# A change to a kernel

A Trainium2 kernel in Tile for eight cores. Each change is traced through the code before it is run; then its result is given, and at the end why.

## The reference

~~~python
import numpy as np
import jax
import jax.numpy as jnp
def _softmax(x, axis=-1):
    return jax.nn.softmax(x, axis=axis)
def _gelu(x):
    return jax.nn.gelu(x, approximate=True)
def _silu(x):
    return jax.nn.silu(x)
def _sigmoid(x):
    return jax.nn.sigmoid(x)
def _layernorm(x, axis=-1, eps=1e-05):
    m = jnp.mean(x, axis=axis, keepdims=True)
    v = jnp.var(x, axis=axis, keepdims=True)
    return (x - m) / jnp.sqrt(v + eps)
def _scatter_add(tgt, idx, src, axis=0):
    return tgt.at[idx].add(src)
def _segment_sum(src, seg, n):
    return jax.ops.segment_sum(src, seg, n)
kernel_name = 'mk_adaln_d1_jaxref_r4_f8030c'
def setup_float32(seed: int=0):
    np.random.seed(seed)
    _w = jnp.asarray
    def _L0_attn_setup():
        import jax, jax.numpy as jnp
        import numpy as np
        BATCH, SEQ, D_MODEL, D_STATE = (4, 1024, 512, 256)
        key = jax.random.key(0)
        kx, kb, kc = jax.random.split(key, 3)
        x = jax.random.normal(kx, (BATCH, SEQ, D_MODEL), dtype=jnp.float32)
        B = jax.random.normal(kb, (D_STATE, D_MODEL), dtype=jnp.float32) * 0.01
        C = jax.random.normal(kc, (D_MODEL, D_STATE), dtype=jnp.float32) * 0.01
        D = jnp.zeros((D_MODEL,), dtype=jnp.float32)
        return {'x': x, 'B': B, 'C': C, 'D': D}
    _L0_attn_in = _L0_attn_setup()
    def _L0_ffn_setup():
        import jax, jax.numpy as jnp
        import numpy as np
        E = 8
        K = 2
        DIM = 512
        INTER = 352
        N_SHARED = 2
        STD = 0.02
        key = jax.random.key(0)
        ks = jax.random.split(key, 9)
        B, S = (2, 512)
        return {'x': jax.random.normal(ks[0], (B, S, DIM), dtype=jnp.float32), 'gate_w': jax.random.normal(ks[1], (E, DIM), dtype=jnp.float32) * STD, 'router_bias': jnp.zeros((E,), dtype=jnp.float32), 'W1': jax.random.normal(ks[2], (E, DIM, INTER), dtype=jnp.float32) * STD, 'W3': jax.random.normal(ks[3], (E, DIM, INTER), dtype=jnp.float32) * STD, 'W2': jax.random.normal(ks[4], (E, INTER, DIM), dtype=jnp.float32) * STD, 'sw1': jax.random.normal(ks[5], (N_SHARED * INTER, DIM), dtype=jnp.float32) * STD, 'sw3': jax.random.normal(ks[6], (N_SHARED * INTER, DIM), dtype=jnp.float32) * STD, 'sw2': jax.random.normal(ks[7], (DIM, N_SHARED * INTER), dtype=jnp.float32) * STD}
    _L0_ffn_in = _L0_ffn_setup()
    _L0_c = _w((lambda *s: np.random.randn(*s).astype(np.float32) * 0.05)(1, 512))
    _L0_wmod = _w((lambda *s: np.random.randn(*s).astype(np.float32) * 0.05)(512, 6 * 512) * 512 ** (-0.5))
    _d = {'L0_attn_x': _L0_attn_in['x'], 'L0_attn_B': _L0_attn_in['B'], 'L0_attn_C': _L0_attn_in['C'], 'L0_attn_D': _L0_attn_in['D'], 'L0_ffn_gate_w': _L0_ffn_in['gate_w'], 'L0_ffn_router_bias': _L0_ffn_in['router_bias'], 'L0_ffn_W1': _L0_ffn_in['W1'], 'L0_ffn_W3': _L0_ffn_in['W3'], 'L0_ffn_W2': _L0_ffn_in['W2'], 'L0_ffn_sw1': _L0_ffn_in['sw1'], 'L0_ffn_sw3': _L0_ffn_in['sw3'], 'L0_ffn_sw2': _L0_ffn_in['sw2'], 'L0_c': _L0_c, 'L0_wmod': _L0_wmod}
    _x0 = _d['L0_attn_x']
    _d['L0_attn_x'] = jax.random.normal(jax.random.fold_in(jax.random.key(0), 1), (1, 2048, 512), dtype=_x0.dtype)
    del _x0
    return _d
def reference_float32(L0_attn_x, L0_attn_B, L0_attn_C, L0_attn_D, L0_ffn_gate_w, L0_ffn_router_bias, L0_ffn_W1, L0_ffn_W3, L0_ffn_W2, L0_ffn_sw1, L0_ffn_sw3, L0_ffn_sw2, L0_c, L0_wmod):
    def _L0_attn_ref(x, B, C, D):
        import jax, jax.numpy as jnp
        import numpy as np
        BATCH, SEQ, D_MODEL, D_STATE = (4, 1024, 512, 256)
        state = jnp.tanh(jnp.einsum('bsd,nd->bsn', x, B))
        return jnp.einsum('bsn,dn->bsd', state, C) + D * x
    def _L0_ffn_ref(x, gate_w, router_bias, W1, W3, W2, sw1, sw3, sw2):
        import jax, jax.numpy as jnp
        import numpy as np
        E = 8
        K = 2
        DIM = 512
        INTER = 352
        N_SHARED = 2
        STD = 0.02
        B, S, D = x.shape
        X = x.reshape(-1, D)
        T = X.shape[0]
        logits = jnp.einsum('td,ed->te', X, gate_w)
        scores = jax.nn.sigmoid(logits)
        sel = scores + router_bias[None, :]
        _, idx = jax.lax.top_k(sel, K)
        w = jnp.take_along_axis(scores, idx, axis=1)
        w = w / jnp.clip(jnp.sum(w, axis=-1, keepdims=True), 1e-12)
        gate_full = jnp.zeros((T, E), dtype=w.dtype).at[jnp.arange(T)[:, None], idx].set(w)
        h1 = jnp.einsum('td,edh->eth', X, W1)
        h3 = jnp.einsum('td,edh->eth', X, W3)
        y = jnp.einsum('eth,ehd->etd', jax.nn.silu(h1) * h3, W2)
        out = jnp.einsum('etd,te->td', y, gate_full)
        shared = jnp.einsum('th,dh->td', jax.nn.silu(jnp.einsum('td,hd->th', X, sw1)) * jnp.einsum('td,hd->th', X, sw3), sw2)
        out = out + shared
        return out.reshape(B, S, D)
    x = L0_attn_x
    mod = (_silu(L0_c) @ L0_wmod).reshape(L0_c.shape[0], 6, 1, -1)
    sa, ca, ga, sb, cb, gb = (mod[:, 0], mod[:, 1], mod[:, 2], mod[:, 3], mod[:, 4], mod[:, 5])
    ga = (2 * (ga >= 0) - 1) * jnp.maximum(jnp.abs(ga), 0.25)
    gb = (2 * (gb >= 0) - 1) * jnp.maximum(jnp.abs(gb), 0.25)
    h = _layernorm(x, axis=-1) * (1 + ca) + sa
    x = x + ga * _L0_attn_ref(h, L0_attn_B, L0_attn_C, L0_attn_D)
    h = _layernorm(x, axis=-1) * (1 + cb) + sb
    x = x + gb * _L0_ffn_ref(h, L0_ffn_gate_w, L0_ffn_router_bias, L0_ffn_W1, L0_ffn_W3, L0_ffn_W2, L0_ffn_sw1, L0_ffn_sw3, L0_ffn_sw2)
    return x
_drawn_inputs = setup_float32
def setup_float32(seed=0):
    import zlib
    import numpy as np
    out = dict(_drawn_inputs(seed))
    spreads = {'L0_attn_D': (0.0, 0.325), 'L0_ffn_router_bias': (0.0, 0.8)}
    factors = {'L0_attn_B': 6.532,
     'L0_attn_C': 6.521,
     'L0_ffn_gate_w': 8.0,
     'L0_ffn_W1': 7.96,
     'L0_ffn_W3': 7.806,
     'L0_ffn_W2': 7.794,
     'L0_ffn_sw1': 3.999,
     'L0_ffn_sw3': 3.911,
     'L0_ffn_sw2': 3.904}
    for name, (base, spread) in spreads.items():
        noise = np.random.default_rng([zlib.crc32(name.encode()), seed]).standard_normal(out[name].shape)
        drawn = base * np.exp(spread * noise) if base else spread * noise
        out[name] = jnp.asarray(drawn.astype(out[name].dtype))
    for name, factor in factors.items():
        out[name] = (out[name] * factor).astype(out[name].dtype)
    return out
def setup_inputs():
    return {k: jnp.asarray(v).astype(jnp.bfloat16) for k, v in setup_float32(0).items()}
def reference(**inputs):
    out = reference_float32(**{k: v.astype(jnp.float32) for k, v in inputs.items()})
    return jax.tree.map(lambda v: v.astype(jnp.bfloat16), out)
~~~

## The kernel

This version passes the check below.

~~~python
from concourse import mybir
import concourse.bass as bass
from concourse.libnrt import PhysicalAddress, get_dma_mask_from_physical, logical_to_physical_core_id
BF = mybir.dt.bfloat16
F32 = mybir.dt.float32
I32 = mybir.dt.int32
ACT = mybir.ActivationFunctionType
ALU = mybir.AluOpType
PE = mybir.EngineType.PE
ENGINES = {PE, mybir.EngineType.Activation, mybir.EngineType.DVE, mybir.EngineType.SP, mybir.EngineType.Pool}
G8 = [list(range(8))]
T = 256
D = 512
E = 8
HID = 352
SH = 704
MO = (0, 128, 224)
def input_shard_spec():
    every = ("core_a", "core_b", "hbm")
    return {"L0_attn_x": (None, every, None), "L0_wmod": (None, every)}
def kernel(tc, ins, outs):
    nc = tc.nc
    v, s, g, pe = nc.vector, nc.scalar, nc.gpsimd, nc.tensor
    out = outs[0]
    with (
        tc.sbuf_pool(name="keep", bufs=1) as K,
        tc.sbuf_pool(name="work", bufs=3) as W,
        tc.psum_pool(name="ps", bufs=1) as PS,
        tc.manual_schedule(engines=ENGINES),
    ):
        banks = [PS.tile([128, 512], F32, name=f"bank{i}") for i in range(8)]
        def f2(i):
            return banks[i][:].rearrange("p (i f) -> p i f", i=2)
        def b4(i):
            return banks[i][:].bitcast(BF).rearrange("p (c f) -> p c f", c=4)
        c_sb = K.tile([128, 4], BF, name="c_sb")
        wm = K.tile([128, 4, 384], BF, name="wm")
        x_sb = K.tile([128, 2, D], BF, name="x_sb")
        b_sb = K.tile([128, 2, D], BF, name="b_sb")
        ct_sb = K.tile([128, 4, 256], BF, name="ct_sb")
        d_row = K.tile([4, 128], BF, name="d_row")
        gw_sb = K.tile([8, D], BF, name="gw_sb")
        rb_bc = K.tile([128, E], BF, name="rb_bc")
        swT = [K.tile([128, 4, SH], BF, name=f"swT{i}") for i in range(2)]
        sw2T = K.tile([128, 6, D], BF, name="sw2T")
        w1 = [K.tile([128, 4, HID], BF, name=f"w1_{e}") for e in range(E)]
        w3 = [K.tile([128, 4, HID], BF, name=f"w3_{e}") for e in range(E)]
        w2 = [K.tile([128, E, 3, 256], BF, name=f"w2_{dh}") for dh in range(2)]
        ident = K.tile([128, 128], BF, name="ident")
        ones = K.tile([128, 128], BF, name="ones")
        upper = K.tile([128, 128], BF, name="upper")
        iota_r = K.tile([128, 256], BF, name="iota_r")
        mhalf = K.tile([128, 2], F32, name="mhalf")
        warm = K.tile([128, 2], F32, name="warm")
        wsrc = ins["L0_wmod"][:, :].rearrange("(p k) n -> p k n", k=4)
        xsrc = ins["L0_attn_x"][0].rearrange("(a p) d -> p a d", p=128)
        nc.sync.dma_start(out=c_sb[:], in_=ins["L0_c"][0].rearrange("(p k) -> p k", k=4))
        v.memset(warm[:], 0.0)
        s.dma_start(out=wm[:, 0:2], in_=wsrc[:, 0:2])
        s.activation(warm[:, 0:1], warm[:, 1:2], ACT.Sigmoid)
        nc.sync.dma_start(out=wm[:, 2:4], in_=wsrc[:, 2:4])
        s.dma_start(out=x_sb[:, 0], in_=xsrc[:, 0])
        nc.sync.dma_start(out=x_sb[:, 1], in_=xsrc[:, 1])
        nc.sync.dma_start(out=b_sb[:], in_=ins["L0_attn_B"][:, :].rearrange("(a p) d -> p a d", p=128))
        nc.sync.dma_start(out=ct_sb[:], in_=ins["L0_attn_C"][:, :].rearrange("(a p) n -> p a n", p=128))
        nc.sync.dma_start(out=gw_sb[:], in_=ins["L0_ffn_gate_w"][:, :])
        nc.sync.dma_start(out=d_row[:], in_=ins["L0_attn_D"][:].rearrange("(c p) -> c p", p=128))
        nc.sync.dma_start(out=rb_bc[:], in_=ins["L0_ffn_router_bias"][:].unsqueeze(0).to_broadcast([128, E]))
        v.memset(ident[:], 0.0)
        g.affine_select(out=ident[:], in_=ident[:], compare_op=ALU.not_equal, fill=1.0, base=0, pattern=[[-1, 128]], channel_multiplier=1)
        v.memset(ones[:], 1.0)
        v.memset(mhalf[:], -0.5)
        g.affine_select(out=upper[:], in_=ones[:], compare_op=ALU.is_gt, fill=0.0, base=0, pattern=[[1, 128]], channel_multiplier=-1)
        g.iota(iota_r[:], pattern=[[1, 256]], base=1, channel_multiplier=0, allow_small_or_imprecise_dtypes=True)
        hs = K.tile([128, 4, 3], BF, name="hs")
        v.memset(hs[:], 1.0)
        for dh in range(2):
            v.memset(w2[dh][0:32, :, 2, :], 0.0)
        hgs = {}
        hgb = [K.tile([128, 4, 256], BF, name=f"hg{i}") for i in range(3)]
        slb = [K.tile([128, 3, 256], BF, name=f"sl{i}") for i in range(2)]
        h3b = [K.tile([128, 3, 256], BF, name=f"h3{i}") for i in range(2)]
        for t in slb + h3b + hgb[:2]:
            g.memset(t[:], 0.0)
        v.memset(hgb[2][:], 0.0)
        def spin(n, bk=7):
            for _ in range(n):
                pe.matmul(banks[bk][:, 0:128], ones[:], ones[:], start=True, stop=True)
        sg = K.tile([128, 4], F32, name="sg")
        scf = K.tile([128, 4], F32, name="scf")
        sc = K.tile([128, 4, 2], BF, name="sc")
        s.activation(sg[:], c_sb[:], ACT.Sigmoid)
        v.tensor_tensor(scf[:], sg[:], c_sb[:], ALU.mult)
        v.tensor_copy(sc[:, :, 0], scf[:])
        v.tensor_tensor(sc[:, :, 1], scf[:], sc[:, :, 0], ALU.subtract)
        def rstd(js, mv, rs):
            v.tensor_scalar(rs, mv[:, js, 1], 1e-5, None, ALU.add)
            g.tensor_tensor(rs, rs, mhalf[:, js], ALU.pow)
        def shift(js, mv, rs, nm):
            v.scalar_tensor_tensor(nm, mv[:, js, 0], -1.0, rs, ALU.mult, ALU.mult)
        def flip(dst_bank, src, quarters):
            for q, (r, c) in enumerate(quarters):
                pe.transpose(banks[dst_bank][:].bitcast(BF)[:, q * 128:(q + 1) * 128], src[:, r, c * 128:(c + 1) * 128], ident[:])
            return banks[dst_bank][:].bitcast(BF)[:, 0:128 * len(quarters)]
        def split(hi, lo, full):
            v.tensor_copy(hi, full)
            v.tensor_tensor(lo, full, hi, ALU.subtract)
        spin(26)
        mp = banks[0][:, 0:6].rearrange("p (q i) -> p q i", i=2)
        for q in range(3):
            for k in range(4):
                pe.matmul(mp[:, q, :], wm[:, k, q * 128:(q + 1) * 128], sc[:, k, :], start=(k == 0), stop=(k == 3))
        mine = K.tile([128, 3], F32, name="mine")
        mods = K.tile([128, 8, 3], F32, name="mods")
        hold = v.tensor_reduce(mine[:], mp[:], mybir.AxisListType.X, ALU.add)
        with tc.collective(replica_groups=G8, shared_outs=[mods[:]], sems=1) as cc:
            (recv,) = cc.sems
            inc = cc.remote_dma_broadcast_einops(mods[:], mine[:], remote_sem=recv, repeat="R p f -> S p R f")
            cc.wait_inc(recv, inc, acquire=[mods[:]])
        def after(dma, inst):
            tc.add_manual_dep(dma.ins, inst.ins.name, mybir.DependencyInfo(mybir.DependencyClass.Sync, mybir.DependencyReason.DATA), reason="the broadcast first")
        def load13(e):
            q = nc.sync.dma_start(out=w1[e][:], in_=ins["L0_ffn_W1"][e].rearrange("(c p) h -> p c h", p=128))
            nc.sync.dma_start(out=w3[e][:], in_=ins["L0_ffn_W3"][e].rearrange("(c p) h -> p c h", p=128))
            return q
        def load2(dh):
            ds = slice(dh * 256, dh * 256 + 256)
            for e in (0, 4):
                for k, (p0, r0) in enumerate(((0, 0), (0, 128), (32, 256))):
                    nc.sync.dma_start(out=w2[dh][p0:128, e:e + 4, k, :], in_=ins["L0_ffn_W2"][e:e + 4, r0:r0 + 128 - p0, ds].rearrange("e p d -> p e d"))
        after(load13(0), hold)
        for i, n in enumerate(("L0_ffn_sw1", "L0_ffn_sw3")):
            nc.sync.dma_start_transpose(out=swT[i][:], in_=ins[n][:, :])
        nc.sync.dma_start_transpose(out=sw2T[:, 0:5, :], in_=ins["L0_ffn_sw2"][:, 0:640])
        nc.sync.dma_start_transpose(out=sw2T[:, 5, :], in_=ins["L0_ffn_sw2"][:, 576:704])
        for e in range(1, E):
            load13(e)
        for dh in range(2):
            load2(dh)
        st1 = K.tile([128, 2, 6], F32, name="st1")
        mv1 = K.tile([128, 2, 2], F32, name="mv1")
        rn = K.tile([128, 2, 2], F32, name="rn")
        rnh = K.tile([128, 2, 2, 2], BF, name="rnh")
        xT = K.tile([128, 2, 4, 128], BF, name="xT")
        bT = K.tile([128, 4, 256], BF, name="bT")
        bcT = K.tile([128, 4, 256], BF, name="bcT")
        cT = K.tile([128, 2, D], BF, name="cT")
        gwT = K.tile([128, 4, E], BF, name="gwT")
        d_f = K.tile([128, 4], F32, name="d_f")
        rn_bc = K.tile([128, 2, T], F32, name="rn_bc")
        GT = K.tile([128, 2, E, 256], BF, name="GT")
        half = GT[:].rearrange("p j e s -> p j (e s)")
        xf = half[:, 0].bitcast(F32).rearrange("p (j d) -> p j d", j=2)
        pr = f2(5)
        for j in range(2):
            v.bn_stats(st1[:, j, :], x_sb[:, j, :])
            s.copy(xT[:, j], flip(3 + j, x_sb, [(j, c) for c in range(4)]).rearrange("p (c t) -> p c t", c=4))
        for j in range(2):
            v.bn_aggr(mv1[:, j, :], st1[:, j, :])
        rstd(slice(0, 2), mv1, rn[:, 0, :])
        spin(4)
        for h in range(2):
            q = flip(1 + h, b_sb, [(a, c) for c in (2 * h, 2 * h + 1) for a in range(2)]).rearrange("p (c n) -> p c n", c=2)
            (s.copy if h else v.tensor_copy)(bT[:, 2 * h:2 * h + 2, :], q)
        pt = banks[0][:, 16:64].bitcast(BF)
        for c in range(4):
            pe.transpose(pt[:, c * E:(c + 1) * E], gw_sb[:, c * 128:(c + 1) * 128], ident[0:8, 0:8])
        pe.transpose(pt[:, 32:36], d_row[:], ident[0:4, 0:4])
        v.tensor_copy(gwT[:], pt[:, 0:32].rearrange("p (c e) -> p c e", c=4))
        v.tensor_copy(d_f[:], pt[:, 32:36])
        def pre(w, first, last):
            for n in range(2):
                for c in (2, 3, 0, 1):
                    pe.matmul(pr[:, n, :].rearrange("p (j t) -> p j t", j=2), w[:, c, n * 128:(n + 1) * 128], xT[:, :, c, :], start=(first and c == 2 and n == 0), stop=(last and c == 1), skip_group_check=True)
        pre(bT, True, False)
        shift(slice(0, 2), mv1, rn[:, 0, :], rn[:, 1, :])
        split(rnh[:, 0], rnh[:, 1], rn[:])
        m6 = mods[:].rearrange("p r f -> p (r f)").rearrange("p (j c) -> p j c", c=4)
        for c in (2, 3, 0, 1):
            if c < 2:
                v.tensor_scalar(bcT[:, c, :], bT[:, c, :], m6[:, 1, c:c + 1], None, ALU.mult)
            else:
                s.activation(bcT[:, c, :], bT[:, c, :], ACT.Copy, scale=m6[:, 1, c:c + 1])
        for i in range(2):
            for j in range(2):
                for h in range(2):
                    pe.matmul(banks[6][:, i * 256 + j * 128:i * 256 + j * 128 + 128], rnh[:, h, i, j:j + 1].to_broadcast([128, 128]), ident[:], start=(h == 0), stop=(h == 1))
        def hat(j):
            s.activation(xf[:, j, :], x_sb[:, j, :], ACT.Identity, bias=rn[:, 1, j:j + 1], scale=rn[:, 0, j:j + 1])
        hat(0)
        s.copy(rn_bc[:], f2(6))
        pre(bcT, False, True)
        split(hs[:, :, 1], hs[:, :, 2], m6[:, 0, :])
        q3 = banks[0][:, 80:86].rearrange("p (n k) -> p n k", n=2)
        gv = K.tile([128, 6, 4], F32, name="gv")
        gh = K.tile([128, 2, 6, 4], BF, name="gh")
        sgn = K.tile([128, 2, 4], F32, name="sgn")
        dc = K.tile([128, 4], F32, name="dc")
        qr = K.tile([128, 2, 2], F32, name="qr")
        top_ = K.tile([128, 2, 4], F32, name="top_")
        g.tensor_scalar(top_[:], m6[:, 2::3, :], 0.25, None, ALU.max)
        g.tensor_scalar(gv[:, 0:2, :], m6[:, 2::3, :], -0.25, None, ALU.min)
        g.tensor_scalar(sgn[:], m6[:, 2::3, :], 0.0, None, ALU.is_ge)
        g.tensor_tensor(top_[:], top_[:], gv[:, 0:2, :], ALU.subtract)
        g.tensor_scalar(dc[:], m6[:, 1, :], 1.0, None, ALU.add)
        g.tensor_tensor(top_[:], top_[:], sgn[:], ALU.mult)
        g.tensor_tensor(dc[:], dc[:], d_f[:], ALU.mult)
        g.tensor_tensor(gv[:, 0:2, :], gv[:, 0:2, :], top_[:], ALU.add)
        g.tensor_tensor(gv[:, 3, :], d_f[:], m6[:, 0, :], ALU.mult)
        g.tensor_tensor(gv[:, 2, :], dc[:], gv[:, 0, :], ALU.mult)
        g.tensor_copy(gh[:, 0, 0:4], gv[:, 0:4])
        g.tensor_tensor(gh[:, 1, 0:4], gv[:, 0:4], gh[:, 0, 0:4], ALU.subtract)
        one_c = gv[:, 4, :]
        gmf = K.tile([128, 4, E], F32, name="gmf")
        gm = K.tile([128, 2, 4, E], BF, name="gm")
        sbp = gh[:, :, 5, :]
        g.tensor_scalar(one_c, m6[:, 4, :], 1.0, None, ALU.add)
        g.tensor_tensor(gmf[:], gwT[:], one_c.unsqueeze(2).to_broadcast([128, 4, E]), ALU.mult)
        for hi, lo, full in ((gm[:, 0], gm[:, 1], gmf[:]), (gh[:, 0, 5, :], gh[:, 1, 5, :], m6[:, 3, :]), (gh[:, 0, 4, :], gh[:, 1, 4, :], one_c)):
            g.tensor_copy(hi, full)
            g.tensor_tensor(lo, full, hi, ALU.subtract)
        uf = K.tile([128, 2, T], F32, name="uf")
        stf = uf
        shi = K.tile([128, 2, T], BF, name="shi")
        slo = K.tile([128, 2, T], BF, name="slo")
        g_bc = K.tile([128, 3, D], F32, name="g_bc")
        wx = xf
        def spread(i, bk, evict=True, to=None):
            for c in range(4):
                for h in range(2):
                    pe.matmul(banks[bk][:, c * 128:(c + 1) * 128], gh[:, h, i, c:c + 1].to_broadcast([128, 128]), ident[:], start=(h == 0 and (evict or c == 0)), stop=(h == 1 and evict), skip_group_check=not evict)
            if evict:
                s.copy(g_bc[:, i, :] if to is None else to, banks[bk][:])
        def flip_c(n):
            q = flip(3 + n, ct_sb, [(a, n) for a in range(4)])
            if n == 0:
                s.copy(cT[:, n, :], q)
        flip_c(0)
        for n in range(2):
            for c in range(4):
                pe.matmul(q3[:, n, :], bT[:, c, n * 128:(n + 1) * 128], hs[:, c, :], start=(n == 0 and c == 0), stop=False, skip_group_check=True)
            for c in range(4):
                pe.matmul(q3[:, n, 0:1], bcT[:, c, n * 128:(n + 1) * 128], hs[:, c, 0:1], start=False, stop=(c == 3), skip_group_check=True)
        spread(2, 1)
        flip_c(1)
        for n in range(2):
            v.tensor_tensor(uf[:, n, :], pr[:, n, :], rn_bc[:, 0, :], ALU.mult)
        v.tensor_copy(qr[:, :, 0], q3[:, :, 0])
        v.tensor_reduce(qr[:, :, 1], q3[:, :, 1:3], mybir.AxisListType.X, ALU.add)
        for n in range(2):
            v.scalar_tensor_tensor(uf[:, n, :], rn_bc[:, 1, :], qr[:, n, 0:1], uf[:, n, :], ALU.mult, ALU.add)
        for n in range(2):
            s.activation(stf[:, n, :], uf[:, n, :], ACT.Tanh, bias=qr[:, n, 1:2])
        s.copy(cT[:, 1, :], banks[4][:].bitcast(BF)[:, 0:512])
        for n in range(2):
            v.tensor_copy(shi[:, n, :], stf[:, n, :])
            v.tensor_tensor(slo[:, n, :], stf[:, n, :], shi[:, n, :], ALU.subtract)
        spread(3, 6, False)
        spread(0, 2)
        hat(1)
        g.tensor_tensor(wx[:, 0, :], xf[:, 0, :], g_bc[:, 2, :], ALU.mult)
        g.tensor_tensor(wx[:, 0, :], wx[:, 0, :], x_sb[:, 0, :], ALU.add)
        g.tensor_tensor(wx[:, 1, :], xf[:, 1, :], g_bc[:, 2, :], ALU.mult)
        g.tensor_tensor(wx[:, 1, :], wx[:, 1, :], x_sb[:, 1, :], ALU.add)
        for j in range(2):
            if j:
                spread(3, 7, False)
            for n in range(2):
                for i, st in enumerate((shi, slo)):
                    pe.matmul(banks[6 + j][:], st[:, n, j * 128:(j + 1) * 128], cT[:, n, :], start=False, stop=(i == 1 and n == 1), skip_group_check=True)
        x1 = K.tile([128, 2, D], F32, name="x1")
        x1hi = xT[:].rearrange("p j c t -> p j (c t)")
        x1lo = bT[:].rearrange("p (j c) t -> p j (c t)", j=2)
        x1T = half[:, 1].rearrange("p (i c t) -> p i c t", i=2, c=4)
        x2 = bcT[:].rearrange("p (j c) t -> p j (c t)", j=2)
        st2 = K.tile([128, 2, 6], F32, name="st2")
        mv2 = K.tile([128, 2, 2], F32, name="mv2")
        rs2 = K.tile([128, 2], F32, name="rs2")
        nm2 = K.tile([128, 2], F32, name="nm2")
        lg = banks[0][:, 64:80].rearrange("p (j e) -> p j e", j=2)
        lq = banks[0][:, 88:104].rearrange("p (j e) -> p j e", j=2)
        qs = K.tile([128, 2, E], F32, name="qs")
        la = K.tile([128, 2, E], F32, name="la")
        def scaled(j):
            v.tensor_tensor(x1[:, j, :], banks[6 + j][:], g_bc[:, 0, :], ALU.mult)
        def added(j):
            v.tensor_tensor(x1[:, j, :], x1[:, j, :], wx[:, j, :], ALU.add)
            s.copy(x1hi[:, j, :], x1[:, j, :])
        def moments(j):
            v.bn_aggr(mv2[:, j, :], st2[:, j, :])
            rstd(slice(j, j + 1), mv2, rs2[:, j:j + 1])
        def low(j):
            g.tensor_tensor(x1lo[:, j, :], x1[:, j, :], x1hi[:, j, :], ALU.subtract)
        def high(j):
            v.tensor_scalar(x2[:, j, :], x1[:, j, :], mv2[:, j, 0:1], rs2[:, j:j + 1], ALU.subtract, ALU.mult)
        def flip_x1(i, src_, j, bk):
            q = flip(bk, src_, [(j, c) for c in range(4)]).rearrange("p (c t) -> p c t", c=4)
            (v.tensor_copy if (i, j) == (1, 1) else s.copy)(x1T[:, i, :, j * 128:(j + 1) * 128], q)
        def logits(i, h):
            for j in range(2):
                for c in range(4):
                    pe.matmul(lg[:, j, :], x1T[:, i, c, j * 128:(j + 1) * 128], gm[:, h, c, :], start=(i == 0 and h == 0 and j == 0 and c == 0), stop=(i == 1 and c == 3), skip_group_check=True)
        h2T = K.tile([128, 4, T], BF, name="h2T")
        def out2(j):
            tj = slice(j * 128, (j + 1) * 128)
            qs_ = [flip(5 + h, x2, [(j, 2 * h), (j, 2 * h + 1)]).rearrange("p (c t) -> p c t", c=2) for h in range(2)]
            for c in range(4):
                if c < 2:
                    v.tensor_scalar(h2T[:, c, tj], qs_[0][:, c, :], one_c[:, c:c + 1], m6[:, 3, c:c + 1], ALU.mult, ALU.add)
                else:
                    s.activation(h2T[:, c, tj], qs_[1][:, c - 2, :], ACT.Identity, bias=m6[:, 3, c:c + 1], scale=one_c[:, c:c + 1])
        ss = K.tile([128, 6, T], BF, name="ss")
        sls = {}
        UP = (2, 3, 4, 1, 5, 6)
        SO = (0, 128, 256, 384, 512, 576)
        def up(a, js=None):
            p = f2(UP[a])
            for j in ((0, 1) if js is None else js):
                tj = slice(0, T) if js is None else slice(j * 128, (j + 1) * 128)
                for i in range(2):
                    for c in range(4):
                        pe.matmul(p[:, i, tj], swT[i][:, c, SO[a]:SO[a] + 128], h2T[:, c, tj], start=(c == 0 and (js is None or (j == 0 and i == 0))), stop=(c == 3), skip_group_check=js is not None)
                if js is None:
                    break
        pk = K.tile([128, 4, 128], BF, name="pk")
        def up_last():
            p = f2(UP[5])
            for c in range(4):
                pe.matmul(p[:, 0, :], pk[:, c, :], h2T[:, c, :], start=(c == 0), stop=(c == 3))
        def up_silu(a):
            lo = 64 if a == 5 else 0
            sls[a] = W.tile([128, T], BF, name="sl")
            s.activation(sls[a][lo:128], f2(UP[a])[lo:128, 0, :], ACT.Silu)
        def up_mul(a):
            if a == 5:
                v.tensor_tensor(ss[64:128, a, :], sls.pop(a)[64:128], f2(UP[a])[0:64, 0, :], ALU.mult)
            else:
                v.tensor_tensor(ss[:, a, :], sls.pop(a)[:], f2(UP[a])[:, 1, :], ALU.mult)
        bcs = [t[:].rearrange("p a f -> p (a f)").bitcast(F32) for t in (b_sb, ct_sb)]
        h2 = K.tile([128, 2, D], BF, name="h2")
        h2f = uf[:].rearrange("p n t -> p (n t)")
        def rows(j):
            g.tensor_tensor(h2f, x2[:, j, :], bcs[0], ALU.mult)
            g.tensor_tensor(h2[:, j, :], h2f, bcs[1], ALU.add)
        scores = K.tile([128, 2, E], F32, name="scores")
        scaled(0)
        added(0)
        spread(4, 2, to=bcs[0])
        spread(5, 3, to=bcs[1])
        v.bn_stats(st2[:, 0, :], x1[:, 0, :])
        moments(0)
        spread(1, 4)
        for c in range(4):
            for h in range(2):
                pe.matmul(lq[:, 0, :], ones[:], gm[:, h, c, :], start=(c == 0 and h == 0), stop=(c == 3 and h == 1), skip_group_check=True)
        for c in range(4):
            for h in range(2):
                pe.matmul(lq[:, 1, :], sbp[:, h, c:c + 1].to_broadcast([128, 128]), gwT[:, c, :], start=False, stop=(c == 3 and h == 1), skip_group_check=True)
        flip_x1(0, x1hi, 0, 1)
        scaled(1)
        high(0)
        v.tensor_tensor(x1[:, 1, :], x1[:, 1, :], wx[:, 1, :], ALU.add)
        low(0)
        out2(0)
        v.bn_stats(st2[:, 1, :], x1[:, 1, :])
        moments(1)
        s.copy(x1hi[:, 1, :], x1[:, 1, :])
        low(1)
        v.tensor_copy(qs[:], lq)
        for i in range(2):
            v.tensor_copy(pk[:, :, 64 - 64 * i:128 - 64 * i], swT[i][:, :, 640:704])
        high(1)
        rows(0)
        rows(1)
        flip_x1(1, x1lo, 0, 7)
        up(0, (0,))
        up(1, (0,))
        flip_x1(0, x1hi, 1, 1)
        up(2, (0,))
        up(3, (0,))
        out2(1)
        flip_x1(1, x1lo, 1, 7)
        logits(0, 0)
        logits(0, 1)
        up(0, (1,))
        logits(1, 0)
        for j in range(2):
            shift(slice(j, j + 1), mv2, rs2[:, j:j + 1], nm2[:, j:j + 1])
        for j in range(2):
            v.scalar_tensor_tensor(la[:, j, :], qs[:, 0, :], nm2[:, j:j + 1], qs[:, 1, :], ALU.mult, ALU.add)
        for a in (1, 2, 3):
            up(a, (1,))
        for j in range(2):
            v.scalar_tensor_tensor(la[:, j, :], lg[:, j, :], rs2[:, j:j + 1], la[:, j, :], ALU.mult, ALU.add)
        s.activation(scores[:], la[:], ACT.Sigmoid)
        s.activation(warm[:, 0:1], scores[:, 0, 0:1], ACT.Silu)
        sel = K.tile([128, 2, E], F32, name="sel")
        top = K.tile([128, 2, 8], F32, name="top")
        mask = K.tile([128, 2, E], F32, name="mask")
        maskb = K.tile([128, 2, E], BF, name="maskb")
        gates = K.tile([128, 2, E], F32, name="gates")
        den = K.tile([128, 2], F32, name="den")
        posm = K.tile([128, 2, E], F32, name="posm")
        v.tensor_tensor(sel[:], scores[:], rb_bc[:].unsqueeze(1).to_broadcast([128, 2, E]), ALU.add)
        for j in range(2):
            v.max(top[:, j, :], sel[:, j, :])
        for j in range(2):
            v.tensor_scalar(mask[:, j, :], sel[:, j, :], top[:, j, 1:2], None, ALU.is_ge)
        v.tensor_copy(maskb[:], mask[:])
        p = banks[0][:, 96:112].rearrange("p (j e) -> p j e", j=2)
        pc = banks[0][:, 128:136]
        for j in range(2):
            pe.matmul(pc, ones[:], maskb[:, j, :], start=(j == 0), stop=(j == 1))
        pe.matmul(p[:, 0, :], upper[:], maskb[:, 0, :], start=True, stop=True)
        pe.matmul(p[:, 1, :], ones[:], maskb[:, 0, :], start=True, stop=False)
        pe.matmul(p[:, 1, :], upper[:], maskb[:, 1, :], start=False, stop=True)
        up(4)
        up_last()
        counts = K.tile([1, E + 3], I32, name="counts")
        for i, k in enumerate((1, 256, 2)):
            v.memset(counts[:, E + i:E + i + 1], k)
        v.tensor_scalar(counts[:, 0:E], pc[0:1, :], 1.0, None, ALU.max)
        v.scalar_tensor_tensor(posm[:], p, 1.0, mask[:], ALU.add, ALU.mult)
        pre = [K.tile([128, 4 + E], F32, name=f"pre{i}") for i in range(4)]
        for t in pre:
            v.memset(t[:], 0.0)
        v.tensor_copy(pre[0][:, 4:], pc)
        PT = K.tile([128, 2, E, 256], BF, name="PT")
        def onehot(e):
            for j in range(2):
                v.tensor_scalar(PT[:, j, e, :], iota_r[:], posm[:, j, e:e + 1], None, ALU.is_equal)
        for a in range(3):
            up_silu(a)
        onehot(0)
        up_mul(0)
        up_silu(3)
        up_mul(1)
        onehot(1)
        up_mul(2)
        up_mul(3)
        ACTE = mybir.EngineType.Activation
        _, regs = nc.values_load_multi_w_load_instructions(
            counts[:], engines=(PE, ACTE), min_val=1, max_val=256,
            skip_runtime_bounds_check_because="clamped to 1..256 on the Vector engine: a count of 256 tokens, or 1 / 256")
        n_sh, a_sh = {}, {}
        def extent(e):
            n_sh[e] = pe.shape_register(e)
            pe.move_shape([n_sh[e]], [[(regs[E], regs[e])]])
        def extent_act(e):
            a_sh[e] = s.shape_register(e), s.shape_register(E + e)
            one, n = regs[E], regs[e]
            s.move_shape([a_sh[e][0]], [[(one, n)]])
            s.move_shape([a_sh[e][1]], [[(regs[E + 1], regs[E + 2]), (one, n)]])
        ring = [2, 3, 7, 0, 4, 1, 5, 6]
        def nb():
            ring.append(ring.pop(0))
            return ring[-1]
        def acc(dh, t):
            return f2(7)[:, t, :] if dh == 0 else f2(t)[:, 0, :]
        def shared2(dh, chunks):
            for a in chunks:
                lo = 0 if a < 5 else 64
                for t in range(2):
                    pe.matmul(acc(dh, t), ss[lo:128, a, t * 128:(t + 1) * 128], sw2T[lo:128, a, dh * 256:dh * 256 + 256], start=(a == 0 and (dh == 1 or t == 0)), stop=False, skip_group_check=True)
        S = K.tile([128, 2, 4, 128], BF, name="S")
        GP = K.tile([128, 2, 512], BF, name="GP")
        gpos = K.tile([128, 2, E], F32, name="gpos")
        pp = K.tile([128, 2, 2], F32, name="pp")
        pph = K.tile([128, 2, 2, 2], F32, name="pph")
        geq = K.tile([128, 2, 2, E], F32, name="geq")
        gg = K.tile([128, 2, 2], F32, name="gg")
        offs = K.tile([1, E], I32, name="offs")
        AX = mybir.AxisListType.X
        def slots():
            for i, d in enumerate((1, 2, 4)):
                g.tensor_tensor(pre[i + 1][:, 4:], pre[i][:, 4:], pre[i][:, 4 - d:4 + E - d], ALU.add)
            g.tensor_scalar(offs[:], pre[3][0:1, 3:3 + E], 512.0, None, ALU.min)
            g.tensor_tensor(gpos[:], posm[:], pre[3][:, 3:3 + E].unsqueeze(1).to_broadcast([128, 2, E]), ALU.add)
            g.tensor_tensor(gpos[:], gpos[:], mask[:], ALU.mult)
        def pairs():
            v.tensor_reduce(pp[:, :, 0], gpos[:], AX, ALU.max)
            v.tensor_reduce(pp[:, :, 1], gpos[:], AX, ALU.add)
            v.tensor_tensor(pp[:, :, 1], pp[:, :, 1], pp[:, :, 0], ALU.subtract)
            for h in range(2):
                g.tensor_scalar(pph[:, :, :, h], pp[:], -256.0 * h, None, ALU.add)
            v.tensor_tensor(geq[:], gpos[:].unsqueeze(2).to_broadcast([128, 2, 2, E]), pp[:].unsqueeze(3).to_broadcast([128, 2, 2, E]), ALU.is_equal)
            g.tensor_tensor(geq[:], geq[:], gates[:].unsqueeze(2).to_broadcast([128, 2, 2, E]), ALU.mult)
        def place(j, w):
            parts = GT[:, j].rearrange("p e s -> p (e s)")
            for h in range(2):
                (g if j else v).tensor_scalar(parts[:, w * 512 + h * 256:w * 512 + h * 256 + 256], iota_r[:], pph[:, j, w, h:h + 1], gg[:, j, w:w + 1], ALU.is_equal, ALU.mult)
        def place_sum(j):
            parts = GT[:, j].rearrange("p e s -> p (e s)")
            v.tensor_tensor(GP[:, j, :], parts[:, 0:512], parts[:, 512:1024], ALU.add)
            nc.sync.dma_start_transpose(out=S[:, j], in_=GP[:, j])
        se = [K.tile([128, 3, 256], BF, name=f"se{e}")[:] for e in range(E)]
        def gather(e):
            extent(e)
            extent_act(e)
            hg = hgs[e] = hgb[e % 3]
            for c2 in range(2):
                p = f2(nb())
                for i in range(2):
                    c = 2 * c2 + i
                    for j in range(2):
                        pe.matmul(p[:, i, :].shape_from_register(n_sh[e]), h2[:, j, c * 128:(c + 1) * 128], PT[:, j, e, :].shape_from_register(n_sh[e]), start=(j == 0), stop=(j == 1))
                s.activation(hg[:, 2 * c2:2 * c2 + 2, :].shape_from_register(a_sh[e][1]), p.shape_from_register(a_sh[e][1]), ACT.Copy)
        def expand(e):
            hg = hgs[e]
            sl, h3 = slb[e % 2], h3b[e % 2]
            for m in range(3):
                p = f2(nb())
                for i, w in enumerate((w1, w3)):
                    for c in range(4):
                        pe.matmul(p[:, i, :].shape_from_register(n_sh[e]), w[e][:, c, MO[m]:MO[m] + 128], hg[:, c, :].shape_from_register(n_sh[e]), start=(c == 0), stop=(c == 3))
                s.activation(sl[:, m, :].shape_from_register(a_sh[e][0]), p[:, 0, :].shape_from_register(a_sh[e][0]), ACT.Silu)
                s.activation(h3[:, m, :].shape_from_register(a_sh[e][0]), p[:, 1, :].shape_from_register(a_sh[e][0]), ACT.Copy)
        up_silu(4)
        up_mul(4)
        gather(0)
        up_silu(5)
        up_mul(5)
        onehot(2)
        gather(1)
        for b in (7, 0):
            ring.remove(b)
        v.tensor_tensor(gates[:], scores[:], mask[:], ALU.mult)
        v.tensor_reduce(den[:], gates[:], mybir.AxisListType.X, ALU.add)
        onehot(3)
        v.tensor_scalar(den[:], den[:], 1e-12, None, ALU.max)
        v.reciprocal(den[:], den[:])
        for j in range(2):
            v.tensor_scalar(gates[:, j, :], gates[:, j, :], den[:, j:j + 1], None, ALU.mult)
        onehot(4)
        def fold(lo):
            g.tensor_tensor(sw2T[:, lo:lo + 2, :], sw2T[:, lo:lo + 2, :], g_bc[:, 1:2, :].to_broadcast([128, 2, D]), ALU.mult)
        fold(0)
        slots()
        fold(2)
        fold(4)
        diag = K.tile([128, 4, 128], BF, name="diag")
        for e in range(E):
            expand(e)
            if e + 2 < E:
                gather(e + 2)
            v.tensor_tensor(se[e], slb[e % 2][:], h3b[e % 2][:], ALU.mult)
            if e + 5 < E:
                onehot(e + 5)
            if e == 1:
                pairs()
            if e == 2:
                v.tensor_reduce(gg[:], geq[:], AX, ALU.add)
                for w in range(2):
                    place(1, w)
                for c in range(4):
                    g.tensor_scalar(diag[:, c, :], ident[:], gv[:, 1, c:c + 1], None, ALU.mult)
            if e in (3, 4):
                place(0, e - 3)
            if e == 4:
                place_sum(0)
        yT = [[K.tile([128, 768], BF, name=f"yT{dh}{i}") for i in range(2)] for dh in range(2)]
        ye = [t for pair in zip(slb, h3b) for t in pair]
        ring.remove(1)
        ys = [K.tile([128, 4, 256], BF, name=f"ys{dh}") for dh in range(2)]
        _, at = nc.values_load_multi_w_load_instructions(
            offs[:], engines=(mybir.EngineType.DVE,), min_val=0, max_val=512,
            skip_runtime_bounds_check_because="a sum of counts, clamped to 512 on the Vector engine")
        def contract(dh, e):
            p = f2(nb())
            for i in range(2):
                for k in range(3):
                    pe.matmul(p[:, i, :].shape_from_register(n_sh[e]), w2[dh][:, e, k, i * 128:i * 128 + 128], se[e][:, k, :].shape_from_register(n_sh[e]), start=(k == 0), stop=(k == 2))
            y = ye[e % 4]
            s.activation(y[:, 0:2, :].shape_from_register(a_sh[e][1]), p.shape_from_register(a_sh[e][1]), ACT.Copy)
            for i in range(2):
                v.tensor_copy(yT[dh][i][:, bass.ds(at[e], 256)], y[:, i, :])
        def turn(dh):
            for q in range(2):
                p = f2(nb())
                for b in range(2):
                    for i in range(2):
                        pe.matmul(p[:, b, i * 128:i * 128 + 128], yT[dh][i][:, (2 * q + b) * 128:(2 * q + b) * 128 + 128], diag[:, 2 * dh + i, :], start=True, stop=True)
                (s.copy if q else v.tensor_copy)(ys[dh][:, 2 * q:2 * q + 2, :], p)
        def combine(dh, t):
            for b in range(4):
                pe.matmul(acc(dh, t), S[:, t, b, :], ys[dh][:, b, :], start=False, stop=(b == 3), skip_group_check=True)
        fin = [[K.tile([128, 256], BF, name=f"fin{dh}{t}") for t in range(2)] for dh in range(2)]
        every = [[K.tile([128, 7, 256], BF, name=f"every{dh}{t}") for t in range(2)] for dh in range(2)]
        def finish(dh, ts):
            ds = slice(dh * 256, dh * 256 + 256)
            for t in ts:
                v.tensor_tensor(fin[dh][t][:], acc(dh, t), x1[:, t, ds], ALU.add)
        def send(dh, pieces):
            ds = slice(dh * 256, dh * 256 + 256)
            rows = out[0, :, ds].rearrange("(r t p) d -> p r t d", r=8, p=128)
            for arm in tc.SwitchCoreId([mybir.EngineType.Pool, mybir.EngineType.SP]):
                rank = arm.logical % 8
                phys = [logical_to_physical_core_id(arm.logical - rank + r, arm.node_id_4, trn_type="TRN2") for r in range(8)]
                lanes = [get_dma_mask_from_physical(p, phys[0]) for p in phys]
                if rank:
                    to = PhysicalAddress.from_phys(phys[0], node_id=arm.node_id_4)
                    for k, t, p0, p1 in pieces:
                        cc.remote_dma(every[dh][t][p0:p1, rank - 1], fin[dh][t][p0:p1], remote_sem=cc.sems[k], pid=to.pnc, routing_id=to.rid, dma_engine_mask=lanes[rank])
                else:
                    if pieces[0][0] == 0:
                        cc.wait_entry_barrier(synchronizes=[t[:] for ts in every for t in ts])
                    for k, t, p0, p1 in pieces:
                        if p0 == 0:
                            nc.sync.dma_start(out=rows[:, 0, t], in_=fin[dh][t][:])
                        cc.wait_inc(cc.sems[k], sum(m.bit_count() for m in lanes[1:]), acquire=[every[dh][t][p0:p1]])
                        nc.sync.dma_start(out=rows[p0:p1, 1:8, t], in_=every[dh][t][p0:p1])
        for e in range(E):
            contract(0, e)
            if e == 3:
                place_sum(1)
        cc_cm = tc.collective(replica_groups=G8, shared_outs=[t[:] for ts in every for t in ts], sems=5)
        cc = cc_cm.__enter__()
        shared2(0, range(6))
        shared2(1, range(2))
        turn(0)
        for e in range(4):
            contract(1, e)
        for t in range(2):
            combine(0, t)
        finish(0, (0, 1))
        send(0, [(0, 0, 0, 128), (1, 1, 0, 128)])
        for e in range(4, E):
            contract(1, e)
        shared2(1, range(2, 4))
        turn(1)
        shared2(1, range(4, 6))
        combine(1, 0)
        finish(1, (0,))
        combine(1, 1)
        finish(1, (1,))
        send(1, [(2, 0, 0, 128), (3, 1, 0, 64), (4, 1, 64, 128)])
        cc_cm.__exit__(None, None, None)
~~~

## The check

Each version is built for the chip and then run in the instruction-level simulator with its race detector on. The run must end, and the outputs must be finite and agree with the reference within bounds. A version can fail by a data race, a semaphore race, a deadlock, NaN or inf, wrong values, a read of memory that it has not written, or a refusal by the build. The simulator fills memory that was never written with NaN and refuses most reads of bytes that still belong to an earlier tile. Tile gives a tile its slot at its first write; tiles of one tag take their slots in the order in which the code first writes them, while other ready work may be reordered; a deadlock over slots is found when the kernel is built. The race detector takes semaphore waits and drains, with what follows from them, as order. Queue order serves between TensorE's matmuls and transposes, except in the row-tile case below; on another engine it does not order a compute instruction's write after an earlier compute instruction's read, whatever the distance. It also counts as data races, when nothing orders them, two engines on one PSUM bank and 32-partition quadrant, reads included; two matmuls from different row tiles of one tiling mode into one bank and quadrant; and two Pool instructions in which different Q7 cores both read or both write the same 16 partitions, the cores being counted from each operand's start partition. A wait on an engine's compute instruction covers its earlier compute instructions. Most reads of SBUF or PSUM bytes last written under another tensor's name are refused, padding included.

## Change 1, to the kernel above

~~~diff
--- before.py
+++ after.py
@@ -616,9 +616,10 @@
         cc_cm = tc.collective(replica_groups=G8, shared_outs=[t[:] for ts in every for t in ts], sems=5)
         cc = cc_cm.__enter__()
         shared2(0, range(6))
-        shared2(1, range(2))
+        for e in range(2):
+            contract(1, e)
         turn(0)
-        for e in range(4):
+        for e in range(2, 4):
             contract(1, e)
         for t in range(2):
             combine(0, t)
@@ -626,8 +627,9 @@
         send(0, [(0, 0, 0, 128), (1, 1, 0, 128)])
         for e in range(4, E):
             contract(1, e)
-        shared2(1, range(2, 4))
+        shared2(1, range(4))
         turn(1)
+        shared2(1, range(4, 6))
         shared2(1, range(4, 6))
         combine(1, 0)
         finish(1, (0,))
~~~

### Trace

1. The diff, hunk by hunk.
 - Hunk 1 removes `shared2(1, range(2))` before `turn(0)` and puts `contract(1, 0)` and `contract(1, 1)` there; the loop after `turn(0)` shrinks to `range(2, 4)`. Touched: ring banks, `ye`, `yT[1]`, and banks 0 and 1 through `acc(1, t)`.
 - Hunk 2 widens `shared2(1, range(2, 4))` to `shared2(1, range(4))` before `turn(1)`, and adds a line `shared2(1, range(4, 6))` in front of the one kept. Touched: banks 0 and 1, `ss`, `sw2T`.
 - No tile, semaphore, tag or shape is added.

2. Are the contracts still complete? Before: e = 0..3, then 4..7. After: 0,1, then 2,3, then 4..7. Each e runs once for dh=1, in ascending order. The order matters because `v.tensor_copy(yT[dh][i][:, bass.ds(at[e], 256)], y[:, i, :])` writes 256 columns, and the next expert overwrites the tail. Ascending order is kept, and `yT[1]` is a different tile from the `yT[0]` that `turn(0)` reads. This closes.

3. Ring banks. The ring begins as [2,3,7,0,4,1,5,6]. `gather(0)` and `gather(1)` pop 2,3,7,0, leaving [4,1,5,6,2,3,7,0]; removing 7 and 0 gives [4,1,5,6,2,3]. The expert loop pops 8·3 + 6·2 = 36, six full turns. `ring.remove(1)` leaves [4,5,6,2,3]. Eight `contract(0, e)` pop 4,5,6,2,3,4,5,6. Then `contract(1,0)` takes 2, `contract(1,1)` takes 3, `turn(0)` takes 4 and 5, `contract(1,2)` takes 6 and `contract(1,3)` takes 2. No open accumulation sits there: `acc(0, t)` is bank 7, `acc(1, t)` banks 0 and 1.
 Bank 2 was last used by `contract(0,3)`, whose ScalarE copy is a tracked read of the same tile, so the new matmul waits for it. `ye[0]` in `contract(1,0)` was last read by the VectorE copies of `contract(0,4)`, again a tracked dependency. This closes.

4. Can the earlier contracts block? `contract(1, 0)` reads `se[0]`, `w2[1]`, `n_sh[0]` and `a_sh[0]`, all set earlier in the code. `turn(0)` needs only `yT[0]` and `diag`. No wait points forward, and the collective sends keep their places. No deadlock appears.

5. Does moving chunks 0 and 1 break the start of accumulation in banks 0 and 1? The flag is `start=(a == 0 and (dh == 1 or t == 0))`. In `shared2(1, range(4))`, a=0 issues t=0 into bank 0 and t=1 into bank 1, both with start set, before any other dh=1 write to those banks. The PSUM page of the Trainium skill says such a matmul clears the bits of the bank over its quadrants; each bank here holds one open group, so nothing else is lost. Chunks 1 to 3 accumulate. This closes.

6. How often does each chunk land in `acc(1, t)`? The calls after the change are `range(4)`: 0,1,2,3; then, after `turn(1)`, `range(4, 6)`: 4,5; then the kept line `shared2(1, range(4, 6))`: 4,5 again. Before the change: 0,1 / 2,3 / 4,5, each once. In the second pass a is 4 or 5, so `start` is False, and the matmul adds where the written bit is set. All 256 columns over 128 partitions were set at a=0. Chunks 4 and 5 are therefore added twice, in both banks.

7. Does anything cancel it? `combine(1, t)` also adds with `start=False`, and `finish` computes `fin = acc(dh, t) + x1`. Nothing subtracts. The surplus is `ss[:, 4]` (128 hidden rows) plus `ss[64:128, 5]` (64 rows): 192 of the 704 shared hidden units, scaled by `gb` through `fold`, for output columns 256..511.
 Size: `sw1` has deviation about 0.08, so h1 is about 0.08·√512 ≈ 1.8, and h3 is similar. With silu(h1)·h3 of order 1.7, 192 terms times 0.078 give about 1.8. `gb` is at least 0.25 in magnitude, so the error is about 0.45 on outputs of order 1 to 2. That is far above bf16 rounding.

8. Row tiles for the repeat: the first pass ends on a=5 with 64 rows at partition 64, and the second begins with a=4 on all 128 rows. These are different tiling modes; the two a=5 passes use the same row tile. The check's row-tile rule names different tiles of one mode, so no race is added. Operands are unchanged in kind, and `ss` and `sw2T` are only read.

9. Weighing: reordering the contracts and delaying chunks 0 and 1 are sound. The duplicated `shared2(1, range(4, 6))` double-counts on every schedule, finite and without any ordering fault. The forecast is wrong values in half of the columns on every core.

Verdict before the run: it gives wrong values (chance of passing: 2 in 100).

### Result

The version gave wrong values.

~~~text
AssertionError: relative error 8.212674e-02 > 2e-2
assert 0.0821267401401195 < 0.02
~~~

## Trying a fix

Step 6 of the trace found this fault: the second `shared2(1, range(4, 6))` adds chunks 4 and 5 to banks 0 and 1 again, which fits the relative error 8.212674e-02 against the bound 2e-2. A repair has to issue each chunk once for dh=1.

~~~diff
--- before.py
+++ after.py
@@ -631,5 +631,4 @@
         turn(1)
         shared2(1, range(4, 6))
-        shared2(1, range(4, 6))
         combine(1, 0)
         finish(1, (0,))
~~~

With one line gone, `range(4)` and `range(4, 6)` cover the six chunks once each, and a=0 still opens banks 0 and 1 with start set. The moved contracts stay. What remains at risk is the reordering: `contract(1, 0)` and `contract(1, 1)` take banks 2 and 3 before `turn(0)` takes 4 and 5, and banks 0 and 1 open later. Every reuse there is a tracked dependency, so a second, hidden fault is unlikely. Chance of passing: 95 in 100.

The patched version passed the check.

The run confirms that deleting one of the two identical lines brings the values within bounds, and that the moved contracts and the delayed chunks 0 and 1 pass with it. It does not test either move alone, and the patched version was not run on a chip. The patch cures the fault and gives up nothing of the reordering; the code shows no other repeated chunk to mend.

## Why change 1 failed

The rule that decides comes from the PSUM page of the Trainium skill: a matmul without `first_mm` accumulates where the written bit is set. Chunk 0 set it over all 256 columns, and nothing clears it before the second pass. Before the change, `range(2)`, `range(2, 4)` and `range(4, 6)` did not overlap, so each chunk was added once. The accumulation rule is the hardware's, so a chip would give the same wrong sum (not run).

The trace in hindsight. Step 6 decided it: the count of chunks and the `start` flag show 4 and 5 added twice.

Step 7 has one false figure, "on outputs of order 1 to 2". With W1 about 0.159, W3 and W2 about 0.156, one expert's output is near 25; two gates summing to 1 give about 18, and `gb` near 0.25 leaves about 4.5. An error near 0.46 in half the columns against that is about 7 percent, which fits the reported error if the metric is a norm ratio; the metric is not printed. The finding stands.

The patched version keeps the moved contracts and the delayed chunks 0 and 1, so the doubts of steps 2 to 5 are settled for the check. Step 8's two passes over chunk 5 are gone there.

To carry over. When a change redistributes the calls that feed one PSUM accumulation, list the chunk indices of all the calls for each accumulator and confirm that each appears once, that its first matmul meets cleared bits or zeroed data (its own start flag, or that of an earlier first matmul in the same bank and quadrant, gives the former), and that no start flag falls in that bank and quadrant between that matmul and the last.
